# A change to a kernel

A Trainium2 kernel in raw Bass for eight cores. Each change is traced through the code before it is run; then its result is given, and at the end why.

## The inputs

The reference program's inputs, by name, type and shape, before any split over the cores:

~~~text
x: float32 [32, 128, 128]
ctx_1024: float32 [32, 120, 128]
itok_BxS2_0_2047: int32 [32, 120]
mask_SxS2_ik1: int32 [128, 120]
mask_1x1xSxS2_ik0: int32 [1, 1, 128, 120]
L0_xattn_Wq: float32 [128, 128]
L0_xattn_bq: float32 [128]
L0_xattn_Wk: float32 [128, 128]
L0_xattn_bk: float32 [128]
L0_xattn_Wv: float32 [128, 128]
L0_xattn_bv: float32 [128]
L0_xattn_Wp: float32 [128, 128]
L0_xattn_bp: float32 [128]
L0_ffn_fast_b: float32 [16, 16]
L0_ffn_w_fc: float32 [512, 128]
L0_ffn_w_proj: float32 [128, 512]
L0_ffn_u: float32 [512, 16]
L0_ffn_v: float32 [16, 128]
L0_ffn_gate: float32 []
L1_xattn_Wq: float32 [128, 128]
L1_xattn_Wk: float32 [128, 128]
L1_xattn_Wv: float32 [128, 128]
L1_ffn_Wg: float32 [128, 8]
L1_ffn_gamma: float32 [8, 128]
L1_ffn_beta: float32 [8, 128]
L1_ffn_W1: float32 [8, 128, 512]
L1_ffn_b1: float32 [8, 512]
L1_ffn_W2: float32 [8, 512, 128]
L1_ffn_b2: float32 [8, 128]
L2_xattn_Wq: float32 [8, 8]
L2_xattn_Wk: float32 [8, 8]
L2_xattn_Wv: float32 [8, 8]
L2_xattn_Wo: float32 [128, 128]
L2_xattn_bo: float32 [128]
L2_ffn_norm_g: float32 [128]
L2_ffn_norm_b: float32 [128]
L2_ffn_slot_g: float32 [128]
L2_ffn_slot_b: float32 [128]
L2_ffn_scale: float32 [1]
L2_ffn_slot_embeds: float32 [16, 64, 128]
L2_ffn_Wg: float32 [16, 128, 256]
L2_ffn_bg: float32 [16, 256]
L2_ffn_Wu: float32 [16, 128, 256]
L2_ffn_bu: float32 [16, 256]
L2_ffn_Wd: float32 [16, 256, 128]
L2_ffn_bd: float32 [16, 128]
L3_xattn_Wq: float32 [128, 128]
L3_xattn_bq: float32 [128]
L3_xattn_Wk: float32 [128, 128]
L3_xattn_bk: float32 [128]
L3_xattn_Wv: float32 [128, 128]
L3_xattn_bv: float32 [128]
L3_xattn_Wo: float32 [128, 128]
L3_xattn_bo: float32 [128]
L3_ffn_scale: float32 [128]
L3_ffn_centroids: float32 [8, 128]
L3_ffn_up_w: float32 [8, 128, 512]
L3_ffn_down_w: float32 [8, 256, 128]
~~~

## The kernel

This version passes the check below. Parts that the changes do not touch are left out, as marked.

~~~python
from contextlib import ExitStack
import numpy as np
import concourse.bass as bass
from concourse import mybir
F32 = mybir.dt.float32
BF16 = mybir.dt.bfloat16
F16 = mybir.dt.float16
I32 = mybir.dt.int32
ALU = mybir.AluOpType
ACT = mybir.ActivationFunctionType
AX = mybir.AxisListType
NCORES = 8
NBATCH, N, D = 32, 128, 128
S2 = 120
NB = NBATCH // NCORES
T = NB * N
H, HD = 16, 8
E1, F1 = 8, 512
E2, SL2, F2 = 16, 64, 256
NS = E2 * SL2
E3, F3 = 8, 256
F0, R0 = 512, 16
# ... lines 23 to 25 left out
BLK = 32
NJ = 128 // BLK
NK = H // NJ
# ... lines 29 to 40 left out
KEEP, N_KEEP = columns(rank=E1, selh=H, sel=E1, v1=D, wg1=E1, gamma=E1, beta=E1, b2=E1, b1=4 * E1, norm_g=1,
                       norm_b=1, slot_g=1, slot_b=1, scale3=1, bd=E2, cent=E3, bgu=4 * E2, bq3=1, bk3=1)
MID, N_MID = columns(fc=F0, pj=F0, q1=D, k1=D, o2=D, slots=NS // 128 * D)
LATE, N_LATE = columns(q3=D, k3=D, v3=D, o3=D)
TINY, N_TINY = columns(fbt=R0, v=D, ut=F0, q8=HD, k8=HD, v8=HD, e8=D)
ROWS = ("L0_xattn_bq", "L0_xattn_bk", "L0_xattn_bv", "L0_xattn_bp", "L2_xattn_bo", "L3_xattn_bv", "L3_xattn_bo")
# ... lines 47 to 51 left out
per("a1", mv=9, rs=3, xn=3 * NB, xn_ps=5, xnt=5, xb=1, kv_ps=2, k=1, vv=1, kexp=1, kn=3, q_ps=1, q=2, exp=1, qk=3,
    kvs_ps=2, qt_ps=1, kvm=1, qt=1, num_ps=2, o=4, ot_ps=2, ot=2, proj_ps=2, x=4, h_ps=4, relu=4, sq=4, dn_ps=2,
    v1_ps=1, v1_sb=1, t_ps=2, t_sb=2, s_ps=2, nm=4, p=2, pt_ps=2, pt=2, pv_ps=2, done=1)
# ... lines 55 to 60 left out
per("m2", xpt=1, lt_ps=8, mx=8, ex=8, rz=8, ed=8, pd_ps=8, pd=8, sl_ps=8, sl_high=8, sl_low=8,
    gu_ps=2 * E2, gelu=2 * E2, ht=2 * E2, high=2 * E2 - LAST2, last=LAST2, low=2 * E2, dn_ps=8, es=8,
    most=7, turn_ps=2, less=3, nmt=2, l_ps=1, even=5, odd=3, bd_ps=3, bd=3, gain=1, ctt=8, cm_ps=2, done=2)
per("m3", xx=1, xpt=3, xlo=1, ds_ps=1, top=7, up_ps=N3, silu=N3, sg=N3, hm=N3, high=N3, low=N3, dn_ps=N3, acc=E3 + 1, stored=2)
RUN = dict(a2=dict(at=0), a3=dict(at=1), m1=dict(mn=0, my=0), m2=dict(mn=1), m3=dict(mn=2, my=1))
CHUNK, PIECE = 2048, 512
# ... lines 67 to 78 stand in the diff
    first = sum(n for step, n in counts.items() if step < (e, c))
    return range(first, first + counts.get((e, c), 0))
def last_pieces():
    return range(pieces(E1, 0).stop, PIECES)
# ... lines 83 to 90 left out
def build(nc, t, out):
    ctx = ExitStack()
    with ctx:
# ... lines 94 to 98 left out
        loaded = semaphores("loaded_", ("x", "ct", "early", "rows", "c", "keep", "mid", "tiny", "mask", "late", "select", "first", "slots",
# ... lines 100 to 102 left out
        def by(name):
            return made[next(engine for engine, names in PREP.items() if name in names)]
        def ready(name, k=1):
            engine, names = next((engine, names) for engine, names in PREP.items() if name in names)
            return made[engine], [n for n, x in enumerate(names, 1) if x == name][k - 1]
# ... lines 108 to 116 left out
        SET = sb("SET", [D, NS])
        WFC = sb("WFC", [D, F0])
        WPJ = sb("WPJ", [128, F0 // 128, D])
        A1 = sb("A1", [D, D])
# ... lines 121 to 133 left out
        def vec(name, k=0, n=1):
            at, _ = KEEP[name]
            return KEP[:, at + k:at + k + n]
        def late(name):
            at, n = LATE[name]
            return LAT[:, at:at + n]
# ... lines 140 to 144 left out
        B1P = sb("B1P", [128, 4 * E1])
        CM2 = sb("CM2", [D, E3])
        CSB = sb("CSB", [128, E3])
        CSQ = sb("CSQ", [D, E3])
        SGB = sb("SGB", [D, 2])
        IDB = sb("IDB", [128, 128], BF16)
        ONE = sb("ONE", [128, 128])
# ... lines 152 to 160 left out
        CT = sb("CT", [D, NB, S2])
# ... lines 162 to 167 left out
        AQT = sb("AQT", [128, NB, D])
# ... lines 169 to 181 left out
        def aa(at, n, *shape):
            return part(AA, at, n, shape)
        QK = aa(0, 1024, 2, NB, D)
        VV = aa(1024, NB * (D + 1), NB, D + 1)
        KVM = aa(1600, NB * 144, NB, 144)
# ... lines 187 to 195 left out
        PTT = aa(3584, 512, NB, N)
        V1 = aa(4096, 512, NB, D)
# ... lines 198 to 201 left out
        MH = sb("MH", [128, NB, D])
        MHT = sb("MHT", [128, NB, D])
# ... lines 204 to 207 left out
        def ma(at, n, *shape):
            return part(MA, at, n, shape)
# ... lines 210 to 280 left out
        RAW = ma(0, N_MID)
        def mid(name):
# ... lines 283 to 289 stand in the diff
            at, n = TINY[name]
            return TIN[0:rows, at:at + n]
        ABS = SET[:, :].rearrange("p (a f) -> p a f", a=2)
        HALF = aa(3584, 1024, 2, F0)
        SCL = [m[:, :, :].rearrange("p b n -> p (b n)") for m in (MH, MHT)]
        FLAT = SMALL[:, :, :, :].rearrange("p a b e -> p (a b e)")
        FBV = FLAT[0:R0, 0:D]
        MKI = FLAT[:, 128:128 + 2 * S2].bitcast(I32).rearrange("p (a b) -> p a b", a=2)
        A8X = FLAT[0:HD, 384:384 + HD]
        BDV = aa(3280, 128)
        SE = mid("slots").rearrange("p (k d) -> p k d", k=8)
# ... lines 301 to 304 left out
        PS = ctx.enter_context(nc.psum_tensor("PS", [128, 8, 512], F32))
        def bank(k, lo=0, hi=512, rows=128):
            return PS[0:rows, k, lo:hi]
        def half4(k):
            return PS[:, k, 0:2 * N].rearrange("p (b n) -> p b n", b=2)
        def bank4(k, n=128, rows=128):
            return PS[0:rows, k, 0:4 * n].rearrange("p (b n) -> p b n", b=4)
# ... lines 312 to 316 left out
        def _(pool):
# ... lines 318 to 346 left out
            pool.tensor_tensor(KHL["a2"][:, 1, :], CT[:, :, :].rearrange("p b n -> p (b n)"), KHL["a2"][:, 0, :],
                               ALU.subtract).then_inc(by("k2l"), 1)
# ... lines 349 to 366 left out
            half, scale = HALF[:, 1, :], SCL[1]
            pool.wait_ge(*ready("compared"))
            step(pool.tensor_tensor(half, ABS[:, 1, :], half, ALU.subtract))
            pool.tensor_tensor(WPJ[:, :, :].rearrange("p c d -> p (c d)"), half, scale, ALU.mult).then_inc(by("wpj"), 1)
            pool.wait_ge(loaded["w1"], 16)
            def gain(k):
                for e in range(E1 // 2 * k, E1 // 2 * k + E1 // 2):
                    last = pool.tensor_scalar(W1G[:, e % (E1 // 2), :], W1[:, e, :], vec("gamma", e), WS, ALU.mult, ALU.mult)
                last.then_inc(by("w1g"), 1)
            gain(0)
            rstd(a1, "a1", 2)
            pool.wait_ge(*ready("slot_mv"))
            pool.tensor_tensor(SRS, SRS, EXPO[:, :], ALU.pow).then_inc(by("slot_rs"), 1)
            pool.wait_ge(*ready("slot_rs"))
            for k in range(8):
                last = pool.tensor_scalar(SE[:, k, :], SE[:, k, :], SMV[:, k, 0:1], SRS[:, k:k + 1], ALU.subtract, ALU.mult)
            last.then_inc(by("slot_xn"), 1)
            def attention(stage, bias):
# ... lines 385 to 387 left out
                pool.tensor_tensor(X[:, :, :], X[:, :, :], BC[:, bias, :].unsqueeze(1).to_broadcast([128, NB, D]),
# ... lines 389 to 393 left out
                    pool.tensor_tensor(ETL[u % 3][0:S2], ET[u % 2][0:S2], ETH[u % 3][0:S2], ALU.subtract).then_inc(sem["at_etl"], 1)
# ... lines 395 to 404 stand in the diff
                        pool.tensor_tensor(X[:, :, :], X[:, :, :], AN[:, :, :], ALU.add).then_inc(sem["m1_xx"], 1)
            def m2():
                v = turn("m2")
                def after(name, k=1):
                    pool.wait_ge(sem["m2_" + name], v("m2_" + name, k))
                def share(k):
                    after("rz", k + 1)
                    pool.tensor_tensor(ED[k % 5][:, :, :], ED[k % 5][:, :, :], RZ2[:, k, :].unsqueeze(2).to_broadcast([128, NB, N]),
# ... lines 413 to 449 left out
        def _(act):
            def copy(dst, src, name):
                act.activation(dst, src, ACT.Copy).then_inc(sem[name], 1)
            def wait(name, k=1):
                act.wait_ge(sem["a1_" + name], k)
            act.dma_start(CT[:, :, :], t["ct"]).then_inc(loaded["ct"], 16)
            act.wait_ge(loaded["ct"], 16)
            act.activation(KHL["a2"][:, 0, :], CT[:, :, :].rearrange("p b n -> p (b n)"), ACT.Copy).then_inc(by("k2h"), 1)
            wait("xn_ps", 1)
            copy(ANT[:, :, :], bank4(1), "a1_xnt")
            kq = QK[0:S2, 1, :, :]
            wait("k")
            act.activation(kq, kq, ACT.Exp).then_inc(sem["a1_kexp"], 1)
            wait("q", 2)
            act.activation(QK[:, 0, :, :], QK[:, 0, :, :], ACT.Exp).then_inc(sem["a1_exp"], 1)
            act.wait_ge(*ready("ones"))
            wait("kv_ps", 2)
            copy(VV[0:S2, :, 0:D], bank4(0, 128, S2), "a1_vv")
# ... lines 468 to 479 stand in the diff
                wait("ot_ps", h + 1)
                copy(ANT[:, 2 * h:2 * h + 2, :], half4((2, 6)[h]), "a1_ot")
            act.wait_ge(*ready("scales_pj"))
# ... lines 483 to 496 stand in the diff
                    wait("sq", c - 1)
                act.activation(R1[:, c % 2, :], bank((1, 2, 3, 0)[c]), ACT.Relu).then_inc(sem["a1_relu"], 1)
            def keys(stage, k):
                made = f"ke{stage[1]}"
                act.wait_ge(*ready(made + "_ps", k + 1))
                act.activation(KE[stage][:, k, :], bank(KEY_BANKS[stage][k], 0, NB * S2), ACT.Copy).then_inc(by(made), 1)
            def high(k):
                act.wait_ge(*ready("betar_ps"))
# ... lines 505 to 520 stand in the diff
                    last = act.activation(SS[:, b, :], SS[:, b, :], ACT.Exp, bias=NM1[:, b:b + 1], accum_out=SM1[:, b:b + 1])
                last.then_inc(sem["a1_p"], 1)
            for h in range(2):
# ... lines 524 to 534 stand in the diff
                def after(name, k=1):
                    act.wait_ge(sem["at_" + name], v("at_" + name, k))
                for h in range(2):
                    after("xn_ps", h + 1)
                    copy(ANT[:, 2 * h:2 * h + 2, :], half4((0, 6)[h]), "at_xnt")
                for h in range(2):
                    after("q_ps", h + 1)
                    act.activation(QHL[:, 0, 2 * N * h:2 * N * h + 2 * N], bank((1, 7)[h], 0, 2 * N), ACT.Identity,
                                   bias=0.0 if stage == "a2" else vec("bq3")).then_inc(sem["at_qh"], 1)
# ... lines 544 to 561 left out
                for u in range(UNITS):
# ... lines 563 to 566 left out
                    act.activation(ET[u % 2][0:S2].rearrange("p (a h) n -> p a (h n)", a=2), src, ACT.Exp,
                                   scale=float(HD) ** -0.5).then_inc(sem["at_exp"], 1)
# ... lines 569 to 572 left out
                    act.activation(ETH[u % 3][0:S2].rearrange("p (a h) n -> p a (h n)", a=2), src, ACT.Exp,
                                   scale=float(HD) ** -0.5).then_inc(sem["at_exp"], 1)
# ... lines 575 to 579 left out
                copy(ANT[:, 3, :], bank(4, 0, N), "at_ot")
            def m1():
                v = turn("m1")
                for s in range(M1N):
                    if s == 4:
                        act.wait_ge(sem["mn_xh_ps"], v("mn_xh_ps", 1))
# ... lines 586 to 592 stand in the diff
                            act.wait_ge(sem["m1_up_ps"], v("m1_up_ps", 4 * e + c + 1))
                            if e:
# ... lines 595 to 603 stand in the diff
                            chunk = p // (CHUNK // PIECE)
                            act.wait_ge(loaded[f"bounce{chunk % 2}"], 16 * (chunk // 2 + 1))
                            src, high_half, _ = piece(p)
                            act.activation(high_half, src, ACT.Copy, scale=WS).then_inc(by("wh"), 1)
# ... lines 608 to 614 left out
            def m2():
                v = turn("m2")
                def after(name, k=1):
                    act.wait_ge(sem["m2_" + name], v("m2_" + name, k))
                def dispatch(k):
# ... lines 620 to 622 left out
                    for b in range(NB):
                        last = act.activation(ED[k % 5][:, b, :], bank(LOGITS[k % 4], 128 * b, 128 * b + 128), ACT.Exp,
                                              bias=NM2[:, k, b:b + 1], accum_out=ZZ2[:, k, b:b + 1])
# ... lines 626 to 631 left out
                def slot_high(k):
                    after("sl_ps", k + 1)
                    act.activation(SLS[:, 2 * k:2 * k + 2, 0, :], bank(SLOTS[k % 2]).rearrange("p (a n) -> p a n", a=2), ACT.Identity,
                                   bias=vec("norm_b")).then_inc(sem["m2_sl_high"], 1)
                def gelu(n):
# ... lines 637 to 642 left out
                    act.activation(GL[e % 2][:, j, :], bank(GU[e % 2][j], 0, 256), ACT.Gelu, scale=1.0 / WS,
                                   bias=vec("bgu", n)).then_inc(sem["m2_gelu"], 1)
# ... lines 645 to 716 left out
        def _(dve):
# ... lines 718 to 750 left out
                dve.scalar_tensor_tensor(low_half, src, WS, high_half, ALU.mult, ALU.subtract).then_inc(by("wl"), 1)
            def a1():
                v = turn("a1")
                x = X
                def after(name, k=1):
                    dve.wait_ge(sem["a1_" + name], k)
# ... lines 757 to 765 left out
                dve.tensor_tensor(heads, raw, high.unsqueeze(2).to_broadcast([S2, 64, HD]), ALU.subtract).then_inc(sem["a1_k"], 1)
# ... lines 767 to 780 left out
                after("kn", 2)
# ... lines 782 to 789 stand in the diff
                for h in range(2):
                    after("kvs_ps", h + 1)
                    ps = bank((1, 3)[h]).rearrange("p (b n) -> p b n", b=2)
                    dve.tensor_tensor(KVM[:, 2 * h:2 * h + 2, 0:D], ps[:, :, 0:D],
                                      early("bd").unsqueeze(1).to_broadcast([128, 2, D]), ALU.mult)
# ... lines 795 to 800 stand in the diff
                    return dve.scalar_tensor_tensor(HALF[:, a, :], w, -1.0, HALF[:, a, :], ALU.mult, ALU.is_gt)
                dve.wait_ge(*ready("half"))
                dve.wait_ge(loaded["mid"], 16)
                step(compare(0))
                for h in range(2):
                    after("num_ps", h + 1)
                    ps = bank((0, 1)[h]).rearrange("p (b n) -> p b n", b=2)
                    dve.reciprocal(DIN[:, 2 * h:2 * h + 2, :], ps[:, :, D:D + H]).then_inc(sem["a1_o"], 1)
# ... lines 809 to 816 left out
                half = HALF[:, 0, :]
                step(dve.tensor_tensor(ABS[:, 0, :], ABS[:, 0, :], half, ALU.subtract))
                step(dve.tensor_tensor(ABS[:, 0, :], ABS[:, 0, :], SCL[0], ALU.mult))
                dve.wait_ge(*ready("low_ps"))
                dve.wait_ge(loaded["rows"], 16)
                dve.scalar_tensor_tensor(WFC[:, :], bank(7), GATE, ABS[:, 0, :], ALU.mult, ALU.add).then_inc(by("wfc"), 1)
# ... lines 823 to 826 left out
                for b in range(NB):
                    after("x", b // 2 + 1)
# ... lines 829 to 835 stand in the diff
                norm(v, "a1", 1, x)
                dve.wait_ge(*ready("half_pj"))
                compare(1).then_inc(by("compared"), 1)
                dve.wait_ge(loaded["keep"], 16)
                dve.tensor_scalar(BUS[:, :], vec("bgu", 2 * E2, 2 * E2), WS, None, ALU.mult)
                dve.tensor_scalar(CM2[:, :], vec("cent", 0, E3), -2.0, None, ALU.mult)
                dve.tensor_tensor(CSQ[:, :], vec("cent", 0, E3), vec("cent", 0, E3), ALU.mult).then_inc(by("cents"), 1)
# ... lines 843 to 846 left out
                dve.wait_ge(loaded["slots"], 16)
                for k in range(4):
                    dve.bn_stats(SST[:, k, :], SE[:, k, :])
                for h in range(2):
# ... lines 851 to 855 left out
                    if h == 0:
                        for k in range(4, 8):
                            other = dve.bn_stats(SST[:, k, :], SE[:, k, :])
                        other.then_inc(by("slot_stats"), 1)
                last.then_inc(sem["a1_mv"], 1)
                stats(v, "a1", 2, x, begun=True)
                dve.wait_ge(*ready("slot_stats"))
                for k in range(8):
                    last = dve.bn_aggr(SMV[:, k, :], SST[:, k, :])
                last.then_inc(by("slot_aggr"), 1)
                dve.wait_ge(*ready("slot_aggr"))
                dve.tensor_scalar(SRS, SMV[:, :, 1], LN_EPS, None, ALU.add).then_inc(by("slot_mv"), 1)
                norm(v, "a1", 2, x)
                dve.wait_ge(loaded["mask"], 32)
                dve.tensor_copy(IDB[:, :], IDN)
                dve.tensor_reduce(NEGL[:, :], IDN.rearrange("p (g a h) -> p a g h", g=4, a=2)[:, 1, :, :], AX.XY, ALU.max, negate=True)
                for g in range(NJ):
                    last = dve.tensor_copy(SELH[BLK * g:BLK * g + BLK, :], vec("selh", 0, H)[0:2 * H])
                last.then_inc(by("consts"), 1)
# ... lines 875 to 883 stand in the diff
                    after("s_ps", h + 1)
                    dve.tensor_tensor(SS[:, own, :], PS[:, (3, 1)[h], 0:2 * S2].rearrange("p (b n) -> p b n", b=2),
                                      MB1[:, :].unsqueeze(1).to_broadcast([128, 2, S2]), ALU.add).then_inc(sem["a1_nm"], 1)
                    after("nm", 2 * h + 1)
                    dve.tensor_reduce(NM1[:, own], SS[:, own, :], AX.X, ALU.max, negate=True).then_inc(sem["a1_nm"], 1)
# ... lines 889 to 894 stand in the diff
                for b in range(NB):
# ... lines 896 to 902 left out
                def after(name, k=1):
                    dve.wait_ge(sem["at_" + name], v("at_" + name, k))
# ... lines 905 to 985 left out
                def after(name, k=1):
                    dve.wait_ge(sem["m1_" + name], v("m1_" + name, k))
# ... lines 988 to 1050 left out
            def m2():
                v = turn("m2")
                x = X
                def after(name, k=1):
                    dve.wait_ge(sem["m2_" + name], v("m2_" + name, k))
# ... lines 1056 to 1084 left out
                def rows(k):
# ... lines 1086 to 1149 left out
                def after(name, k=1):
                    dve.wait_ge(sem["m3_" + name], v("m3_" + name, k))
# ... lines 1152 to 1209 left out
        def _(pe):
            mm = pe.matmul
            def flip(k, src, rows=128, cols=128, n=4):
                for b in range(n):
                    last = pe.transpose(PS[0:cols, k, rows * b:rows * b + rows], src[0:rows, b, :], IDN[0:rows, 0:rows])
                return last
# ... lines 1216 to 1220 left out
            def warm_up(k, n):
                table = EAR[:, 0:512].bitcast(BF16).rearrange("p (n a) -> p a n", a=2)[:, 1, :]
                for _ in range(n):
                    mm(bank(k), table[:, 0:128], table, start=True, stop=True)
            def warm(k, n):
                for _ in range(n):
                    mm(bank(k), SELX[:, SEL_QH, 0, :], SELX[:, SEL_QH, :, :], start=True, stop=True)
# ... lines 1228 to 1231 left out
            def a1():
                def after(name, k=1):
                    pe.wait_ge(sem["a1_" + name], k)
                def inc(ins, name):
                    ins.then_inc(sem["a1_" + name], 1)
                def beta_rows(r):
                    for g in range(4):
                        last = mm(bank(5)[BLK * g:BLK * g + BLK, :], BETAS[:, r, BLK * g:BLK * g + BLK], W1[:, 4 * r + g, :],
                                  start=(r == 0), stop=(r == 1))
                    return last
                def beta_columns():
# ... lines 1243 to 1249 stand in the diff
                    dst = bank(KEY_BANKS[stage][k], 0, NB * S2)
                    mm(dst, SELX[:, SEL_KH, k, :], KHL[stage][:, 0, :], start=True, stop=False)
                    mm(dst, SELX[:, SEL_KL, k, :], KHL[stage][:, 1, :], start=False, stop=True).then_inc(by(f"ke{stage[1]}_ps"), 1)
                def warm_ones(n):
                    table = ONE[:, :].bitcast(BF16)
# ... lines 1255 to 1267 stand in the diff
                    last = mm(bank(3, 128 * b, 128 * b + 128, S2), CT[:, b, :], early("wk0"), start=False, stop=(b == NB - 1))
                inc(last, "kv_ps")
                inc(turned(1, AN, "a1_xn", 1), "xn_ps")
                warm_ones(2)
# ... lines 1272 to 1274 left out
                inc(last, "q_ps")
                for b in range(NB):
                    last = mm(bank(0, 128 * b, 128 * b + 128, S2), CT[:, b, :], early("wv0"), start=False, stop=(b == NB - 1))
                inc(last, "kv_ps")
                pe.wait_ge(loaded["tiny"], 16)
                e8 = tiny("e8", HD)
                mm(bank(6, 0, D, R0), tiny("fbt"), tiny("v"), start=True, stop=True)
# ... lines 1282 to 1298 stand in the diff
                    for b in range(2):
# ... lines 1300 to 1322 stand in the diff
                        last = mm(half4((2, 6)[h])[:, b % 2, :], OO[:, b, :], IDN, start=False, stop=(b % 2 == 1))
                    inc(last, "ot_ps")
                for h in range(2):
                    after("ot", h + 1)
# ... lines 1327 to 1343 stand in the diff
                        last = pe.transpose(half4((0, 3)[h])[:, b % 2, :], AN[:, b, :], IDN)
                    inc(last, "xn_ps")
# ... lines 1346 to 1354 stand in the diff
                        after("sq", max(c, h) + 1)
                        for b in (2 * h, 2 * h + 1):
# ... lines 1357 to 1372 stand in the diff
                        last = pe.transpose(half4((0, 3)[h])[:, b % 2, :], AN[:, b, :], IDN)
                    inc(last, "xn_ps")
                for h in range(2):
                    after("xnt", h + 4)
                    mm(bank((1, 0)[h], 0, 2 * N), A1[:, :], ANT[:, 2 * h:2 * h + 2, :], start=True, stop=True).then_inc(sem["a1_t_ps"], 1)
                for h in range(2):
                    after("t_sb", h + 1)
# ... lines 1380 to 1386 stand in the diff
                        last = pe.transpose(bank((0, 3)[h], N * (b % 2), N * (b % 2) + N, S2), SS[:, b, :], IDN)
                    inc(last, "pt_ps")
                after("v1_sb")
                for h in range(2):
                    after("pt", h + 1)
# ... lines 1392 to 1397 stand in the diff
                last.then_inc(by("v3_ps"), 1)
                for k in range(NK):
                    pe.wait_ge(*(ready("ke2", 3 + k) if k < 2 else ready("ke3", k - 1)))
# ... lines 1401 to 1408 stand in the diff
                    pe.wait_ge(sem["at_" + name], v("at_" + name, k))
                if stage == "a2":
                    pe.wait_ge(*ready("masks"))
                    pe.wait_ge(*ready("consts"))
                    pe.wait_ge(*ready("ke2", NK))
                    pe.wait_ge(*ready("va2", 2))
                    pe.wait_ge(*ready("bda"))
                else:
                    pe.wait_ge(*ready("ke3", NK))
                    pe.wait_ge(*ready("va3", 2))
# ... lines 1419 to 1445 left out
                def scores(b, r):
# ... lines 1447 to 1456 left out
                    for k in range(NK):
                        for i, j in enumerate(js):
                            rows = slice(BLK * j, BLK * j + BLK)
# ... lines 1460 to 1463 left out
                def turned_scores(u):
# ... lines 1465 to 1474 left out
                    for k in range(NK):
                        for a, dst in enumerate(banks):
                            rows = slice(BLK * (2 * r + a), BLK * (2 * r + a) + BLK)
                            mm(bank(dst, N * k, N * k + N, S2), ke[rows, k, S2 * b:S2 * b + S2], QE[rows, k, N * b:N * b + N],
                               start=(stage == "a3" and k == 0), stop=False)
                def less_maxima(u):
# ... lines 1481 to 1484 left out
                    for k in range(NK):
                        for a, dst in enumerate(banks):
                            j = 2 * r + a
                            rows = slice(BLK * j, BLK * j + BLK)
# ... lines 1489 to 1544 left out
            def m1():
                v = turn("m1")
                def after(name, k=1):
                    pe.wait_ge(sem["m1_" + name], v("m1_" + name, k))
                for s in range(M1N):
                    if s == 5:
                        pe.wait_ge(loaded["w2"], 16)
                    if s == 0:
                        pe.wait_ge(*ready("consts", 1))
                    if s == 11:
                        pe.wait_ge(*ready("w1l", 1))
                        pe.wait_ge(*ready("b1p", 1))
                        pe.wait_ge(*ready("v3", 1))
                    if s == 11 + 4 * E1 // 4:
                        pe.wait_ge(*ready("w1l", 2))
# ... lines 1560 to 1569 stand in the diff
                        after("xht", 2)
# ... lines 1571 to 1573 left out
                    if s >= 11:
                        e, c = divmod(s - 11, 4)
                        if e < E1:
# ... lines 1577 to 1585 left out
                            if n == 0:
# ... lines 1587 to 1592 stand in the diff
                            for b in range(NB):
# ... lines 1594 to 1610 left out
                def after(name, k=1):
                    pe.wait_ge(sem["m2_" + name], v("m2_" + name, k))
# ... lines 1613 to 1720 left out
            def m3():
                v = turn("m3")
                def after(name, k=1):
                    pe.wait_ge(sem["m3_" + name], v("m3_" + name, k))
# ... lines 1725 to 1740 left out
                def down(n):
# ... lines 1742 to 1747 left out
                    for b in range(cols.start // N, cols.stop // N):
                        dst = downs(e, b)
                        h, l = (HMS[m % 4][:, i, N * b:N * b + N] for i in range(2))
                        half = e == E3 - 1 and b >= NB // 2
# ... lines 1752 to 1808 left out
def kernel(**inputs):
# ... lines 1810 to 1820 left out
    def select(*thirds):
# ... lines 1822 to 1829 left out
    every = dict(
        early=pack(EARLY, 128, wk0=g["L0_xattn_Wk"].T, wv0=g["L0_xattn_Wv"].T, wq0=g["L0_xattn_Wq"].T, wp0=g["L0_xattn_Wp"].T,
                   idn=eye, bd=(head[:, None] == head[None, :]).astype(np.float32)),
        keep=pack(KEEP, 128, rank=np.tile(np.arange(E1, 0, -1, dtype=np.float32), (128, 1)),
# ... lines 1834 to 1840 left out
        mid=pack(MID, 128, fc=g["L0_ffn_w_fc"].T, pj=g["L0_ffn_w_proj"].T.reshape(4, 128, D).transpose(1, 0, 2),
                 q1=g["L1_xattn_Wq"], k1=g["L1_xattn_Wk"], o2=g["L2_xattn_Wo"].T,
                 slots=g["L2_ffn_slot_embeds"].reshape(NS // 128, 128, D).transpose(1, 0, 2)),
        late=pack(LATE, 128, q3=g["L3_xattn_Wq"], k3=g["L3_xattn_Wk"], v3=g["L3_xattn_Wv"], o3=g["L3_xattn_Wo"]),
        tiny=pack(TINY, R0, fbt=g["L0_ffn_fast_b"].T, v=g["L0_ffn_v"], ut=g["L0_ffn_u"].T, q8=g["L2_xattn_Wq"],
                  k8=g["L2_xattn_Wk"], v8=g["L2_xattn_Wv"], e8=(np.arange(HD)[:, None] == dim[None, :]).astype(np.float32)),
        rows=np.concatenate([g[name].reshape(-1) for name in ROWS] + [g["L0_ffn_gate"].reshape(1), g["L2_ffn_scale"].reshape(1)])[None],
        select=np.stack([select(0, 1), select(2), select(0, 2), select(1)], axis=1),
        mask1=g["mask_SxS2_ik1"], mask2=g["mask_1x1xSxS2_ik0"].reshape(N, S2),
        w1=g["L1_ffn_W1"].transpose(1, 0, 2), w2=g["L1_ffn_W2"].reshape(E1, F1 // 128, 128, D).transpose(2, 0, 1, 3),
# ... lines 1851 to 1869 left out
~~~

## The check

Each version is built for the chip and then run in the instruction-level simulator with its race detector on. The run must end, and the outputs must be finite and agree with the reference within bounds. A version can fail by a data race, a semaphore race, a deadlock, NaN or inf, wrong values, a read of memory that it has not written, or a refusal by the build. The simulator fills memory that was never written with NaN and refuses most reads of bytes that still belong to an earlier tile.

## Change 1, to the kernel above

~~~diff
--- before.py
+++ after.py
@@ -67,12 +67,12 @@
 SPLIT = 3 * E2 * F2 + 2 * E3 * F3 + E3 * F3
 PIECES = SPLIT // PIECE
 PREP = dict(
-    pool=("one", "ones", "k2l", "betas", "va2", "va2", "wpj", "w1g", "slot_rs", "slot_xn", "va3", "va3", "w1g"),
-    scalar=("k2h", "fbv", "a8x", "abs", "a1w", "half", "half_pj", "o2", "betar", "k3h", "w1h", "ke2", "ke2", "ke2", "ke2", "ke3", "ke3", "ke3", "ke3", "set", "set",
+    pool=("one", "ones", "k2l", "betas", "va2", "va2", "wpj", "w1g", "slot_rs", "slot_xn", "w1g", "va3", "va3"),
+    scalar=("k2h", "fbv", "a8x", "a1w", "abs", "half", "half_pj", "o2", "betar", "w1h", "k3h", "ke2", "ke2", "ke2", "ke2", "ke3", "ke3", "ke3", "ke3", "set", "set",
             "w1h") + ("wh",) * PIECES,
-    vector=("scales", "bdv", "wfc", "scales_pj", "bda", "compared", "cents", "slot_stats", "slot_aggr", "slot_mv", "consts", "masks",
-            "sgb", "b1p", "k3l", "w1l", "v3", "w1l", "w1l") + ("wl",) * PIECES,
-    tensor=("tiny_ps", "a1w_ps", "sums_ps", "low_ps", "bda_ps", "o2_ps", "betar_ps", "ke2_ps", "k3_ps", "beta_ps", "ke2_ps", "ke2_ps", "ke2_ps",
+    vector=("bdv", "scales", "wfc", "scales_pj", "bda", "compared", "cents", "slot_stats", "slot_aggr", "slot_mv", "consts", "masks",
+            "sgb", "k3l", "b1p", "w1l", "v3", "w1l", "w1l") + ("wl",) * PIECES,
+    tensor=("tiny_ps", "a1w_ps", "low_ps", "sums_ps", "sums_pj_ps", "betar_ps", "bda_ps", "o2_ps", "k3_ps", "beta_ps", "ke2_ps", "ke2_ps", "ke2_ps", "ke2_ps",
             "v3_ps", "ke3_ps", "ke3_ps", "ke3_ps", "ke3_ps", "set_ps", "set_ps"))
 def pieces(e, c):
     counts = {(i, j): 2 if j == 2 else 1 for i in range(1, E1) for j in range(4) if (1, 0) < (i, j) < (E1 - 1, 2)}
@@ -283,7 +283,7 @@
             at, n = MID[name]
             return RAW[:, at:at + n]
         W1G = ma(2432, 2048, E1 // 2, F1)
-        V32 = ma(4480, NB * D, NB, D)
+        V32 = aa(0, NB * D, NB, D)
         KHL = {stage: ma(4992 + 480 * i, NB * S2).bitcast(F16).rearrange("p (a n) -> p a n", a=2) for i, stage in enumerate(KE)}
         TIN = ma(6400, N_TINY)
         def tiny(name, rows=R0):
@@ -395,10 +395,10 @@
             def m1():
                 v = turn("m1")
                 rstd(v, "mn")
+                pool.wait_ge(*ready("w1l", 2))
+                gain(1)
                 pool.wait_ge(*ready("v3"))
                 split("a3", V32[0:S2])
-                pool.wait_ge(*ready("w1l", 2))
-                gain(1)
                 for s in range(M1N):
                     if s == 3:
                         pool.wait_ge(sem["my_xn"], v("my_xn", NB))
@@ -468,12 +468,12 @@
             act.wait_ge(*ready("tiny_ps"))
             act.activation(FBV, bank(6, 0, D, R0), ACT.Copy).then_inc(by("fbv"), 1)
             act.activation(A8X, bank(6, 128, 128 + HD, HD), ACT.Copy).then_inc(by("a8x"), 1)
-            act.wait_ge(loaded["mid"], 16)
-            act.activation(ABS.rearrange("p a f -> p (a f)"), RAW[:, 0:2 * F0], ACT.Abs).then_inc(by("abs"), 1)
             wait("qt_ps")
             copy(AQT[:, :, :], bank4(2), "a1_qt")
             act.wait_ge(*ready("a1w_ps"))
-            act.activation(A1[:, :], bank(7, 0, 128), ACT.Copy).then_inc(by("a1w"), 1)
+            act.activation(A1[:, :], bank(5, 0, 128), ACT.Copy).then_inc(by("a1w"), 1)
+            act.wait_ge(loaded["mid"], 16)
+            act.activation(ABS.rearrange("p a f -> p (a f)"), RAW[:, 0:2 * F0], ACT.Abs).then_inc(by("abs"), 1)
             act.wait_ge(*ready("scales"))
             act.activation(HALF[:, 0, :], SCL[0], ACT.Copy, scale=0.5).then_inc(by("half"), 1)
             for h in range(2):
@@ -483,14 +483,11 @@
             act.activation(HALF[:, 1, :], SCL[1], ACT.Copy, scale=0.5).then_inc(by("half_pj"), 1)
             act.wait_ge(*ready("o2_ps"))
             act.activation(W2O[:, :], bank(7, 384, 512), ACT.Copy).then_inc(by("o2"), 1)
-            act.wait_ge(*ready("betar_ps"))
-            act.activation(AQT[:, :, :].rearrange("p b n -> p (b n)"), bank(5), ACT.Copy).then_inc(by("betar"), 1)
             for h in range(2):
                 wait("xn_ps", h + 2)
                 copy(ANT[:, 2 * h:2 * h + 2, :], half4((0, 3)[h]), "a1_xnt")
-            act.wait_ge(loaded["keep"], 16)
-            act.wait_ge(*ready("k3_ps"))
-            act.activation(KHL["a3"][:, 0, :], bank(7, 0, NB * S2), ACT.Identity, bias=vec("bk3")).then_inc(by("k3h"), 1)
+            act.wait_ge(*ready("betar_ps"))
+            act.activation(PTT[:, :, :].rearrange("p b n -> p (b n)"), bank(5), ACT.Copy).then_inc(by("betar"), 1)
             for c in range(4):
                 wait("h_ps", c + 1)
                 if c >= 2:
@@ -505,16 +502,17 @@
                 act.wait_ge(*ready("w1g", k + 1))
                 act.activation(W1S[:, E1 // 2 * k:E1 // 2 * k + E1 // 2, 0:F1], W1G, ACT.Copy).then_inc(by("w1h"), 1)
             high(0)
-            for k in range(NK):
-                keys("a2", k)
-            wait("v1_ps")
-            copy(V1[0:S2, :, :], bank4(2, D, S2), "a1_v1_sb")
             for h in range(2):
                 wait("xn_ps", h + 4)
                 copy(ANT[:, 2 * h:2 * h + 2, :], half4((0, 3)[h]), "a1_xnt")
             for h in range(2):
                 wait("t_ps", h + 1)
                 act.activation(AQT[:, 2 * h:2 * h + 2, :], half4((1, 0)[h]), ACT.Copy, scale=float(D) ** -0.5).then_inc(sem["a1_t_sb"], 1)
+            wait("v1_ps")
+            copy(V1[0:S2, :, :], bank4(2, D, S2), "a1_v1_sb")
+            act.wait_ge(loaded["keep"], 16)
+            act.wait_ge(*ready("k3_ps"))
+            act.activation(KHL["a3"][:, 0, :], bank(7, 0, NB * S2), ACT.Identity, bias=vec("bk3")).then_inc(by("k3h"), 1)
             for h in range(2):
                 wait("nm", 2 * h + 2)
                 for b in (2 * h, 2 * h + 1):
@@ -524,11 +522,13 @@
                 wait("pt_ps", h + 1)
                 copy(PTT[0:S2, 2 * h:2 * h + 2, :], PS[0:S2, (0, 3)[h], 0:2 * N].rearrange("p (b n) -> p b n", b=2), "a1_pt")
             for k in range(NK):
+                keys("a2", k)
+            for k in range(NK):
                 keys("a3", k)
-            act.wait_ge(*ready("sgb"))
-            for k in range(2):
+            def set_half(k):
+                act.wait_ge(*ready("sgb"))
                 act.wait_ge(*ready("set_ps", k + 1))
-                act.activation(SET[:, 512 * k:512 * k + 512], bank((6, 0)[k]), ACT.Identity, bias=SGB[:, 1:2],
+                act.activation(SET[:, 512 * k:512 * k + 512], bank(3 + k), ACT.Identity, bias=SGB[:, 1:2],
                                scale=SGB[:, 0:1]).then_inc(by("set"), 1)
             def attention(stage):
                 v = turn(stage)
@@ -586,7 +586,6 @@
                         copy(MHT[:, :, :].rearrange("p b n -> p (b n)").bitcast(F16)[:, 0:T], bank(1), "m1_xht")
                     if s == 11:
                         act.wait_ge(*ready("b1p", 1))
-                        act.wait_ge(*ready("va3", 2))
                     if s >= 11:
                         e, c = divmod(s - 11, 4)
                         if e < E1:
@@ -595,9 +594,11 @@
                                 act.wait_ge(sem["m1_dn_ps"], v("m1_dn_ps", 4 * (e - 1) + c + 1))
                             act.activation(HID[:, c, :], bank(5 + (4 * e + c) % 3), ACT.Relu, scale=1.0 / WS,
                                            bias=B1P[:, 4 * e + c:4 * e + c + 1]).then_inc(sem["m1_ring"], 1)
-                        if (e, c) == (0, 1):
+                        if (e, c) == (0, 0):
                             act.wait_ge(sem["m1_xn_ps"], v("m1_xn_ps", 1))
                             copy(ANT[:, :, :], bank4(0), "m1_xht")
+                        if e == 0 and 1 <= c <= 2:
+                            set_half(c - 1)
                         if (e, c) == (1, 1):
                             high(1)
                         for p in last_pieces() if (e, c) == (E1, 0) else pieces(e, c):
@@ -782,8 +783,6 @@
                 dve.tensor_tensor(heads, heads, inverse.unsqueeze(2).to_broadcast([S2, 64, HD]), ALU.mult).then_inc(sem["a1_kn"], 1)
                 after("qk", 1)
                 dve.reciprocal(QKR[:, 0:64], QKS[:, 0:64]).then_inc(sem["a1_qk"], 1)
-                dve.wait_ge(*ready("sums_ps"))
-                dve.tensor_scalar(SCL[0], bank(4), 1.0 / D, 1e-5, ALU.mult, ALU.max).then_inc(by("scales"), 1)
                 dve.wait_ge(loaded["early"], 16)
                 dve.wait_ge(*ready("tiny_ps"))
                 dve.tensor_tensor(BDV, bank(6, 256, 384), early("bd"), ALU.mult).then_inc(by("bdv"), 1)
@@ -795,6 +794,8 @@
                     last = dve.tensor_tensor(KVM[:, 2 * h:2 * h + 2, D:D + H], ps[:, :, D:D + 1].to_broadcast([128, 2, H]),
                                              BD[:, :, 0].unsqueeze(1).to_broadcast([128, 2, H]), ALU.mult)
                 last.then_inc(sem["a1_kvm"], 1)
+                dve.wait_ge(*ready("sums_ps"))
+                dve.tensor_scalar(SCL[0], bank(4), 1.0 / D, 1e-5, ALU.mult, ALU.max).then_inc(by("scales"), 1)
                 def compare(a):
                     w = RAW[:, F0 * a:F0 * a + F0]
                     dve.tensor_tensor(ABS[:, a, :], w, HALF[:, a, :], ALU.is_gt)
@@ -829,7 +830,8 @@
                     last = dve.bn_stats(AST[:, b, :], x[:, b, :])
                 last.then_inc(sem["a1_mv"], 1)
                 stats(v, "a1", 1, x, begun=True)
-                dve.tensor_scalar(SCL[1].rearrange("p (c d) -> p c d", c=4), bank(5, 0, 128).unsqueeze(1).to_broadcast([128, 4, D]),
+                dve.wait_ge(*ready("sums_pj_ps"))
+                dve.tensor_scalar(SCL[1].rearrange("p (c d) -> p c d", c=4), bank(0, 0, 128).unsqueeze(1).to_broadcast([128, 4, D]),
                                   1.0 / F0, 1e-5, ALU.mult, ALU.max).then_inc(by("scales_pj"), 1)
                 dve.wait_ge(*ready("bda_ps"))
                 dve.tensor_tensor(BDA[:, :], bank(4, 0, D), early("bd"), ALU.mult).then_inc(by("bda"), 1)
@@ -875,9 +877,6 @@
                 dve.tensor_scalar(MB1[:, :], MKI[:, 0, :], 0.0, -BIG, ALU.is_equal, ALU.mult)
                 dve.tensor_scalar(MB2[:, :], MKI[:, 1, :], 0.0, -1e20, ALU.is_equal, ALU.mult).then_inc(by("masks"), 1)
                 dve.tensor_scalar(SGB[:, :], vec("slot_g", 0, 2), SCALE2, None, ALU.mult).then_inc(by("sgb"), 1)
-                dve.wait_ge(*ready("beta_ps"))
-                dve.tensor_tensor(B1P[:, :], bank(6, 136, 136 + 4 * E1), vec("b1", 0, 4 * E1), ALU.add)
-                dve.tensor_copy(CSB[:, :], bank(6, 168, 168 + E3)).then_inc(by("b1p"), 1)
                 dve.wait_ge(*ready("masks"))
                 for h in range(2):
                     own = slice(2 * h, 2 * h + 2)
@@ -889,6 +888,9 @@
                 dve.wait_ge(*ready("k3h"))
                 dve.scalar_tensor_tensor(KHL["a3"][:, 1, :], bank(7, 0, NB * S2), vec("bk3"), KHL["a3"][:, 0, :], ALU.add,
                                          ALU.subtract).then_inc(by("k3l"), 1)
+                dve.wait_ge(*ready("beta_ps"))
+                dve.tensor_tensor(B1P[:, :], bank(6, 136, 136 + 4 * E1), vec("b1", 0, 4 * E1), ALU.add)
+                dve.tensor_copy(CSB[:, :], bank(6, 168, 168 + E3)).then_inc(by("b1p"), 1)
                 low(0)
                 after("p", 2)
                 step(dve.reciprocal(RM1[:, :], SM1[:, :]))
@@ -1243,7 +1245,7 @@
                     rows = IDN.rearrange("p (g r) -> p r g", g=4)[:, 0:2, :]
                     b1 = bank(6, 136, 136 + 4 * E1).rearrange("p (r g c) -> p r g c", r=2, g=4)
                     for c in range(4):
-                        mm(b1[:, :, :, c], AQT[:, c, :], rows, start=True, stop=True)
+                        mm(b1[:, :, :, c], PTT[:, c, :], rows, start=True, stop=True)
                     pe.wait_ge(*ready("cents"))
                     mm(bank(6, 168, 168 + E3), ONE[:, :], CSQ[:, :], start=True, stop=True).then_inc(by("beta_ps"), 1)
                 def keys(stage, k):
@@ -1255,13 +1257,12 @@
                     for _ in range(n):
                         mm(bank(7, 0, 256), table[:, 0:128], table, start=True, stop=True)
                 pe.wait_ge(*ready("one"))
-                warm_ones(16)
+                warm_ones(14)
                 pe.wait_ge(loaded["first"], 16)
                 for k, row, n in ((3, BK0, S2), (0, BV0, S2), (2, BQ0, N)):
-                    warm_ones(3)
                     mm(bank(k, 0, T, n), ONE[0:1, 0:n], FIRST[:, D * row:D * row + D].unsqueeze(1).to_broadcast([1, NB, D]),
                        start=True, stop=False)
-                warm_ones(8)
+                warm_ones(2)
                 pe.wait_ge(loaded["ct"], 16)
                 pe.wait_ge(loaded["early"], 16)
                 for b in range(NB):
@@ -1282,17 +1283,13 @@
                 mm(bank(6, 128, 128 + HD, HD), tiny("q8", HD), tiny("k8", HD), start=True, stop=True)
                 mm(bank(6, 256, 384), e8, tiny("v8", HD).unsqueeze(1).to_broadcast([HD, H, HD]), start=True,
                    stop=True).then_inc(by("tiny_ps"), 1)
-                warm_ones(6)
+                warm_ones(3)
                 after("exp")
                 inc(flip(2, QK[:, 0]), "qt_ps")
                 pe.wait_ge(loaded["mid"], 16)
-                mm(bank(7, 0, 128), mid("q1"), mid("k1"), start=True, stop=True).then_inc(by("a1w_ps"), 1)
-                pe.wait_ge(*ready("ones"))
-                pe.wait_ge(*ready("abs"))
-                mm(bank(4), ONE[:, :], ABS[:, 0, :], start=True, stop=True)
-                for c in range(4):
-                    last = mm(bank(5, 0, D), ONE[:, :], ABS[:, 1, D * c:D * c + D], start=(c == 0), stop=(c == 3))
-                last.then_inc(by("sums_ps"), 1)
+                mm(bank(5, 0, 128), mid("q1"), mid("k1"), start=True, stop=True).then_inc(by("a1w_ps"), 1)
+                pe.wait_ge(*ready("fbv"))
+                mm(bank(7), FBV, tiny("ut"), start=True, stop=True).then_inc(by("low_ps"), 1)
                 after("kn", 3)
                 after("vv")
                 for h in range(2):
@@ -1300,23 +1297,19 @@
                         last = mm(bank((1, 3)[h], 256 * b, 256 * b + D + 1), QK[0:S2, 1, 2 * h + b, :],
                                   VV[0:S2, 2 * h + b, :], start=True, stop=True)
                     inc(last, "kvs_ps")
-                pe.wait_ge(*ready("a1w"))
-                pe.wait_ge(*ready("fbv"))
-                mm(bank(7), FBV, tiny("ut"), start=True, stop=True).then_inc(by("low_ps"), 1)
-                pe.wait_ge(*ready("a8x"))
-                pe.wait_ge(*ready("half"))
-                mm(bank(4, 0, D), e8, A8X.unsqueeze(1).to_broadcast([HD, H, HD]), start=True, stop=True).then_inc(by("bda_ps"), 1)
+                pe.wait_ge(*ready("abs"))
+                mm(bank(4), ONE[:, :], ABS[:, 0, :], start=True, stop=True).then_inc(by("sums_ps"), 1)
                 after("qt")
+                after("kvm")
+                for h in range(2):
+                    for b in range(2):
+                        last = mm(bank((0, 1)[h], 256 * b, 256 * b + D + H), AQT[:, 2 * h + b, :], KVM[:, 2 * h + b, :],
+                                  start=True, stop=True)
+                    inc(last, "num_ps")
                 after("qk", 3)
                 pe.wait_ge(*ready("bdv"))
                 for b in range(NB):
                     mm(half4((2, 6)[b // 2])[:, b % 2, :], QK[:, 0, b, :], IDN, start=(b % 2 == 0), stop=False)
-                after("kvm")
-                for h in range(2):
-                    for b in range(2):
-                        last = mm(bank((0, 1)[h], 256 * b, 256 * b + D + H), AQT[:, 2 * h + b, :], KVM[:, 2 * h + b, :],
-                                  start=True, stop=True)
-                    inc(last, "num_ps")
                 for h in range(2):
                     after("o", h + 3)
                     for b in (2 * h, 2 * h + 1):
@@ -1327,17 +1320,19 @@
                     for b in (2 * h, 2 * h + 1):
                         last = mm(half4((3, 2)[h])[:, b % 2, :], ANT[:, b, :], early("wp0"), start=True, stop=True)
                     inc(last, "proj_ps")
+                for c in range(4):
+                    last = mm(bank(0, 0, D), ONE[:, :], ABS[:, 1, D * c:D * c + D], start=(c == 0), stop=(c == 3))
+                last.then_inc(by("sums_pj_ps"), 1)
+                pe.wait_ge(*ready("betas"))
+                pe.wait_ge(loaded["w1"], 16)
+                pe.wait_ge(*ready("a1w"))
+                beta_rows(0)
+                beta_rows(1).then_inc(by("betar_ps"), 1)
+                pe.wait_ge(*ready("a8x"))
+                pe.wait_ge(*ready("half"))
+                mm(bank(4, 0, D), e8, A8X.unsqueeze(1).to_broadcast([HD, H, HD]), start=True, stop=True).then_inc(by("bda_ps"), 1)
                 pe.wait_ge(*ready("wfc"))
                 mm(bank(7, 384, 512), BDV, mid("o2"), start=True, stop=True).then_inc(by("o2_ps"), 1)
-                pe.wait_ge(*ready("betas"))
-                pe.wait_ge(loaded["w1"], 16)
-                pe.wait_ge(*ready("scales_pj"))
-                beta_rows(0)
-                beta_rows(1).then_inc(by("betar_ps"), 1)
-                pe.wait_ge(loaded["select"], 16)
-                pe.wait_ge(*ready("k2l"))
-                pe.wait_ge(*ready("bda"))
-                keys("a2", 0)
                 for h in range(2):
                     for b in (2 * h, 2 * h + 1):
                         after("xn", NB + b + 1)
@@ -1346,9 +1341,6 @@
                 after("xnt", 3)
                 for c in range(4):
                     inc(mm(bank((1, 2, 3, 0)[c]), WFC[:, 128 * c:128 * c + 128], ANT[:, :, :], start=True, stop=True), "h_ps")
-                pe.wait_ge(loaded["late"], 16)
-                pe.wait_ge(*ready("o2"))
-                mm(bank(7, 0, NB * S2), late("k3"), CT[:, :, :], start=True, stop=True).then_inc(by("k3_ps"), 1)
                 pe.wait_ge(*ready("wpj"))
                 for h in range(2):
                     for c in range(4):
@@ -1357,16 +1349,13 @@
                             last = mm(half4(1 + h)[:, b % 2, :], R2[:, c, 128 * b:128 * b + 128], WPJ[:, c, :],
                                       start=(c == 0 and b % 2 == 0), stop=(c == 3 and b % 2 == 1))
                     inc(last, "dn_ps")
-                pe.wait_ge(*ready("betar"))
-                beta_columns()
-                keys("a2", 1)
-                for k in (2, 3):
-                    pe.wait_ge(*ready("ke2", k - 1))
-                    keys("a2", k)
                 after("x", 4)
                 for b in range(NB):
                     last = mm(bank(2, 128 * b, 128 * b + 128, S2), CT[:, b, :], vec("v1", 0, D), start=True, stop=True)
                 inc(last, "v1_ps")
+                pe.wait_ge(loaded["late"], 16)
+                pe.wait_ge(*ready("o2"))
+                mm(bank(7, 0, NB * S2), late("k3"), CT[:, :, :], start=True, stop=True).then_inc(by("k3_ps"), 1)
                 for h in range(2):
                     for b in (2 * h, 2 * h + 1):
                         after("xn", 2 * NB + b + 1)
@@ -1380,7 +1369,14 @@
                     for b in (2 * h, 2 * h + 1):
                         last = mm(bank((3, 1)[h], S2 * (b % 2), S2 * (b % 2) + S2), AQT[:, b, :], CT[:, b, :], start=True, stop=True)
                     inc(last, "s_ps")
-                warm_up(0, 5)
+                pe.wait_ge(*ready("betar"))
+                pe.wait_ge(*ready("o2"))
+                beta_columns()
+                pe.wait_ge(loaded["select"], 16)
+                pe.wait_ge(*ready("k2l"))
+                pe.wait_ge(*ready("bda"))
+                keys("a2", 0)
+                keys("a2", 1)
                 for h in range(2):
                     after("p", h + 1)
                     for b in (2 * h, 2 * h + 1):
@@ -1392,6 +1388,9 @@
                     for b in (2 * h, 2 * h + 1):
                         last = mm(half4(1 + h)[:, b % 2, :], PTT[0:S2, b, :], V1[0:S2, b, :], start=True, stop=True)
                     inc(last, "pv_ps")
+                for k in (2, 3):
+                    pe.wait_ge(*ready("ke2", k - 1))
+                    keys("a2", k)
                 pe.wait_ge(*ready("k3l"))
                 for b in range(NB):
                     last = mm(bank(7, 128 * b, 128 * b + 128, S2), CT[:, b, :], late("v3"), start=True, stop=True)
@@ -1401,8 +1400,9 @@
                     keys("a3", k)
                 pe.wait_ge(*ready("slot_xn"))
                 pe.wait_ge(*ready("b1p"))
-                flip(6, SE[:, 0:4, :]).then_inc(by("set_ps"), 1)
-                flip(0, SE[:, 4:8, :]).then_inc(by("set_ps"), 1)
+                flip(3, SE[:, 0:4, :]).then_inc(by("set_ps"), 1)
+                pe.wait_ge(*ready("ke3", 3))
+                flip(4, SE[:, 4:8, :]).then_inc(by("set_ps"), 1)
             def attention(stage):
                 v = turn(stage)
                 def after(name, k=1):
@@ -1560,10 +1560,9 @@
                     if s == 11 + 4 * E1 // 2:
                         pe.wait_ge(*ready("w1l", 3))
                     if s == 3:
-                        pe.wait_ge(*ready("set", 2))
-                        warm(5, 6)
                         turned(1, MH, "mn_xh", v("mn_xh", 1)).then_inc(sem["mn_xh_ps"], 1)
-                        warm(5, 4)
+                        pe.wait_ge(*ready("ke3", NK))
+                        warm(5, 3)
                     if s == 11 + 1:
                         turned(0, AN, "my_xn", v("my_xn", 1)).then_inc(sem["m1_xn_ps"], 1)
                     if s == 11 + 3:
@@ -1587,6 +1586,8 @@
                                 after("xlo")
                             mm(bank(5 + n % 3), high, flat[:, T:2 * T], start=False, stop=True).then_inc(sem["m1_up_ps"], 1)
                         if 1 <= e <= E1:
+                            if c == 0 and e == 1:
+                                pe.wait_ge(*ready("set", 2))
                             if c == 0 and e >= 3:
                                 after("acc", e - 2 + (e > 4))
                             after("ring", 4 * (e - 1) + c + 1)
~~~

### Trace

1. Diff, in order.
   - PREP tables are reordered, with new `sums_pj_ps`.
   - `V32` moves from `ma(4480)` to `aa(0)`.
   - Pool: `gain(1)` goes before the a3 `split`.
   - Act: `a1w` reads bank 5 and precedes `abs`. `betar` goes to `PTT`. `k3h` and the a2 `keys` are later. `set_half` reads banks 3 and 4 inside m1. The `va3` wait goes, and the second xht copy moves to (0,0).
   - DVE: `scales` follows `kvm`, `scales_pj` reads bank 0, and `b1p` follows `k3l`.
   - PE: fewer warm-ups; `low`, the sums, num, `betar`, `bda`, `k3`, the beta columns and the keys are re-placed; the set flips use banks 3 and 4; the m1 waits are changed.

2. Do increments follow the tables? `ready` turns a name into its position on that engine.
   - Act: k2h, fbv, a8x, a1w, abs, half, half_pj, o2, betar, w1h from `high(0)`, k3h, ke2 x4, ke3 x4, set x2 at (0,1) and (0,2), w1h at (1,1), then wh, since pieces begin past (1,0). This matches.
   - PE: tiny, a1w, low, sums, sums_pj, betar, bda, o2, k3, beta, ke2 x4, v3, ke3 x4, set x2. This matches.
   - DVE: bdv, scales, wfc, scales_pj, bda, compared, and later sgb, k3l, b1p, w1l. This matches.
   - Pool: w1g, slot_rs, slot_xn, w1g, va3 x2. This matches.

3. Does the early part of a1 close a wait cycle?
   - PE: qt_ps, a1w_ps, fbv, low_ps, kn and vv, kvs_ps, abs, sums_ps, qt and kvm, num_ps.
   - Act: tiny_ps, fbv, a8x, qt, a1w, abs, scales, half.
   - DVE: bdv, kvs, kvm, sums_ps, scales, half, `compare(0)`, num.
   - `abs` needs only a1w_ps and the load; `scales` needs sums_ps, which PE issues before it asks for kvm. There is no cycle.

4. `pe.wait_ge(*ready("ones"))` is removed. Can PE read an unfilled VV column or ONE? `warm_ones` already reads all of `ONE[:, :]` after "one". Act waits "ones" before its "a1_vv" copy, and PE does `after("vv")` before kvs and before the sums.

5. Bank 5: a1w_ps at 0:128 is read by act's `a1w`; `beta_rows` has `pe.wait_ge(*ready("a1w"))`. The dropped `scales_pj` wait guarded the old sums in bank 5, which are no longer there.

6. Bank 7: low_ps is read by DVE in wfc. `o2` waits wfc, `k3` waits o2, and v3 waits k3l, which itself follows k3h. The `warm_ones` warm-ups on bank 7 all precede low. Each reuse is ordered.

7. Bank 4: the sums are read by `scales`. `bda` waits "half", which act makes after waiting scales. `keys("a2", 0)` then waits "bda".

8. Bank 0 for sums_pj: num of h=0 was there. PE waited `after("o", h + 3)` up to 4, and "ot" up to 2, before it, so the num readers are finished if o 3 and 4 are the products; those lines are left out, but the same count already guarded later bank-0 use. Next writer: the transposes into bank 0, after `xn` NB+1. DVE issues norm 1 after the scales_pj read, and its queue is strict FIFO; the Trainium skill's VectorE page says the next op, unless it is not held, does not start until the pipe empties, though that is no data-visibility fence. Here the hazard is a write after a read, with a semaphore from a later DVE op to PE, so the read is finished.

9. ABS: is row 1 altered before sums_pj reads it? `compare(1)` waits half_pj, which follows scales_pj, which waits sums_pj_ps. `compare(0)` likewise follows sums_ps through half.

10. Num before the QK identity products: banks 0 and 1 were read for vv and kvm, and both are waited on. Bank 2's qt copy is covered by `after("qt")`. Bank 6 was read by fbv and a8x (earlier than qt on act) and by `bdv`, which is waited on. QK itself keeps `after("qk", 3)`.

11. `betar` into `PTT = aa(3584, 512)`: this is exactly `HALF[:, 0, :]`. Suspicion: act overwrites HALF while DVE still uses it. Act waits o2_ps earlier, PE issues o2 only after "wfc", and DVE's last use of HALF row 0 precedes wfc. Pool reads HALF row 1 only. The overlap is harmless.

12. Does PTT survive until `beta_columns`? The next visible writer is act's "a1_pt" copy, after pt_ps, which PE issues after `beta_columns`; matmuls complete in order. AA names on left-out lines cannot be checked. AQT, the old home, is free for `t_sb`. V1 at 4096 shares HALF row 1, and PE waited wpj before v1_ps.

13. Key banks are not printed, but the old waits (bda, betar, then ke2 1 and 2) fit 4,5,4,5. Now key 0 follows bda, key 1 follows betar, and keys 2 and 3 wait ke2 1 and 2. Act reads a2 keys only after the pt copies; PE issued two keys before pt and asks for ke2 after pv. No cycle results.

14. Middle chain: act takes v1 and k3h before `nm`; PE issues v1_ps and k3_ps before the third xn, and k3 needs only late and o2. DVE: s_ps, nm, k3h, k3l, beta_ps, b1p, low(0). beta_ps comes right after s_ps on PE. Progress is assured. Bank 2 for v1 follows `after("x", 4)`; banks 3 and 1 for s follow the xnt and t_sb reads.

15. Set flips: bank 3 last held pt of h=1, and PE waited "pt" 2. Bank 4 is guarded by ke3 3, the read of key 2. Bank 6 is now free after b1p; up n=1 writes it later and PE waits b1p at s=11.

16. m1: act at s=11 takes up_ps 1, rings, then waits m1_xn_ps 1. PE sends that at s=12 ahead of up n=1, needing my_xn but not act's ring 2. Act then handles n=1 with set_half(0) and n=2 with set_half(1). PE waits set 2 at s=15, when up_ps 3 has been issued since s=13. That ends without deadlock. Do left-out router matmuls at s=14 touch banks 3 or 4? Those lines are not printed.

17. `ke3` NK now guards warm on bank 5 at s=3. Bank 1 at s=3 needs the pv read, which precedes MH through X.

18. V32 at `aa(0)`: QK's readers on PE precede v3_ps, which DVE's V32 write needs. Pool's split, later than before, runs before the pool m1 loop. The act wait on va3 belonged to V32 in MA; it now lies elsewhere. `gain(1)` waits w1l 2, which follows v3 in the DVE table, so the later v3 wait adds nothing. PE's a3 still waits va3 2.

19. Weighing: no cycle or unguarded access is seen. The riskiest new access is `betar` in PTT over HALF, closed by `pe.wait_ge(*ready("wfc"))` before o2. What remains is hidden AA aliases and m1 bank use. The forecast is a pass; a data race would be the likeliest failure.

Verdict before the run: it passes the check (chance of passing: 77 in 100).

### Result

The version failed with a data race.

~~~text
PsumBankConflict: PSUM bank conflict (core 0): DVE READ(PS) and the earlier Activation READ(PS) both use PSUM bank 6, partitions 0-31, and nothing orders them: the earlier instruction is Activation instruction #8 and engine DVE is only synchronized with Activation instructions through #5.
Prior Instruction I-308 : ACT Activation out=[dt.float32@SMALL_set+384:[[416, 8], [1, 8]]] in=[dt.float32@PS_set+3200:[[4096, 8], [1, 8]], 0, 1, 0] func=ActivationFunctionType.Copy  update:S[made_by_scalar]++1
Current Instruction I-1134 : DVE TensorTensor wait:S[made_by_tensor]>=1 out=[dt.float32@AA_set+3280:[[4640, 128], [1, 128]]] in=[dt.float32@PS_set+3328:[[4096, 128], [1, 128]], dt.float32@EAR_set+640:[[768, 128], [1, 128]]] op=AluOpType.mult  update:S[made_by_vector]++1
~~~

## Trying a fix

Activation #8 is the `A8X` copy (SMALL_set+384), reading PS_set+3200, bank 6 at column 128. I-1134 is DVE's `BDV` product, reading PS_set+3328, column 256 of the same bank. Both follow `tiny_ps`, which orders each behind PE but not behind the other; DVE knows Activation only through #5, the second `ACT.Exp`. Before the change, DVE first waited for `sums_ps`, which PE issued after `abs`, and Activation made `abs` after `a8x`. Moving the `scales` pair behind `kvm` removed that hidden order. A repair can order the two reads. A DVE wait on `a8x` covers both Activation reads of bank 6 and leaves the moved sums in place. The other printed banks read by both engines are handed over through PE or a direct wait.

~~~diff
--- before.py
+++ after.py
@@ -786,4 +786,5 @@
                 dve.wait_ge(loaded["early"], 16)
                 dve.wait_ge(*ready("tiny_ps"))
+                dve.wait_ge(*ready("a8x"))
                 dve.tensor_tensor(BDV, bank(6, 256, 384), early("bd"), ALU.mult).then_inc(by("bdv"), 1)
                 for h in range(2):
~~~

`a8x` is Activation's third `made` count and follows `fbv`, so one wait orders `BDV` after both reads of bank 6. Activation reaches it after `vv` and `tiny_ps`, neither of which needs `bdv`, so no cycle forms. PE's next write of bank 6 still waits for `bdv`. The main risk is a second fault hidden by this one, in the AA aliases of `PTT` and `V32` or in m1's use of banks 3 and 4. Chance of passing: 77 in 100.

The patched version passed the check.

The run confirms that ordering `BDV` behind `a8x` clears the conflict and that no second fault stops the check; the patched version was not run on a chip. The patch cures the fault and keeps every line of the change. It gives up the overlap of VectorE's queue from `BDV` on with the copies into `FBV` and `A8X`. The `tiny_ps` wait above it is now redundant. No hunk was tested alone.

## Why change 1 failed

The deciding rule is on the Trainium skill's PSUM page: no two engines may access one bank and quadrant at once, reads against reads included, whatever the columns. A shared producer such as `tiny_ps` orders each reader behind TensorE and gives the readers no order between themselves. Before the change, the chain from `abs` through `sums_ps` gave that order.

That page measured ScalarE read with VectorE read raising `PSUM_COLLISION` and mostly returning wrong data, so a chip would be harmed where the two overlap (not run).

The trace in hindsight. Step 10 had both readers in hand: "Bank 6 was read by fbv and a8x (earlier than qt on act) and by `bdv`, which is waited on." It checked only that the next TensorE writer came after them, and left the order between the two readers unasked. Step 3 also listed the new VectorE order, with `bdv` ahead of `sums_ps`, but tested it for cycles alone.

The hunk that takes `dve.wait_ge(*ready("sums_ps"))` from above `BDV` was printed. Listing what that wait carried would have led to ScalarE's `a8x`, and would have shown that the remaining `ready("tiny_ps")` stands in front of both readers.

Step 19's "No cycle or unguarded access is seen" is therefore false on its second half. Its riskiest access, `betar` in `PTT`, was not the fault; the patched version keeps that placement and passes.

To carry over. When a wait moves later on an engine or is removed, list every earlier event it carried through other engines, then check each PSUM access it used to precede against every other engine's access to that bank and quadrant, reads against reads included.
